# A change to a kernel

A Trainium2 kernel in raw Bass. Each change is traced through the code before it is run; then its result is given, and at the end why.

## The inputs

From the reference program:

~~~python
kernel_name = 'mk_adaln_d1_jaxref_r8_f5c877'
~~~

The reference program's inputs, by name, type and shape:

~~~text
L0_attn_x: float32 [8, 256, 128]
L0_attn_Wq: float32 [16, 128, 64]
L0_attn_Wk: float32 [16, 128, 64]
L0_attn_Wv: float32 [16, 128, 64]
L0_attn_Wp: float32 [1024, 128]
L0_attn_bp: float32 [128]
L0_attn_rel_table: float32 [33, 16]
L0_ffn_Wr: float32 [128, 8]
L0_ffn_br: float32 [8]
L0_ffn_W1: float32 [8, 128, 512]
L0_ffn_b1: float32 [8, 512]
L0_ffn_W2: float32 [8, 512, 128]
L0_ffn_b2: float32 [8, 128]
L0_ffn_gamma: float32 [128]
L0_ffn_beta: float32 [128]
L0_ffn_token_mask: int32 [4, 256]
L0_c: float32 [8, 128]
L0_wmod: float32 [128, 768]
~~~

## The kernel

This version passes the check below. Parts that the changes do not touch are left out, as marked.

~~~python
import concourse.bass as bass
from concourse import mybir
from contextlib import ExitStack
def adaln_attention_moe_kernel(nc, x, Wq, Wk, Wv, Wp, bp, rel_table, Wr, br, W1, b1, W2, b2,
                               gamma, beta, c, wmod, out):
    f32 = mybir.dt.float32
    f32r = mybir.dt.float32r
    bf16 = mybir.dt.bfloat16
    i32 = mybir.dt.int32
    ALU = mybir.AluOpType
    ACT = mybir.ActivationFunctionType
    X = mybir.AxisListType.X
    B, T, C = x.shape
    H, _, D = Wq.shape
    E, _, F = W1.shape
    P = 128
    REL = 16
    NT = B * T // P
    TPB = T // P
    assert (T, C, D, H, TPB) == (256, P, 64, 16, 2)
    CAP = -(-B * T * 5 // (4 * E))
    SLOTS = E * CAP
    TRASH = SLOTS
    NOWHERE = 2 * B * T
    SLOT_TILES = SLOTS // P
    PAIR = 2 * CAP // P
    HALF = CAP % P
    assert 2 * CAP == PAIR * P and 2 * HALF == P
    HG = 4
    NHG = H // HG
    GROUPS = B * NHG
    UNROLL = 2 * NHG
    FT = F // P
    EPS = 1e-5
    NEG = -1e30
    SCALE = float(D) ** -0.5
    BAND = P + T - 1
    BITS = 30
    DIGIT = 3
    ROUNDS = BITS // DIGIT
    CANDS = 2 ** DIGIT - 1
    ROUND_UNROLL = 5
    MODS = 6
    OUT_CHUNKS = 4
    SA, CA, GA, SB, CB, GB = range(MODS)
    ctx = ExitStack()
    with ctx:
        def sb(name, shape, dt=f32, within=ctx):
            return within.enter_context(nc.sbuf_tensor(name, shape, dt))
        def sem(name):
            return ctx.enter_context(nc.semaphore(name))
        mod_dram = nc.dram_tensor("mod_dram", [B, MODS * C], f32, kind="Internal").ap()
        band_dram = nc.dram_tensor("band_dram", [H, BAND], f32, kind="Internal").ap()
        h2_dram = nc.dram_tensor("h2_dram", [B * T, C], f32, kind="Internal").ap()
        ye_dram = nc.dram_tensor("ye_dram", [B * T * 2, C], f32, kind="Internal").ap()
# ... lines 56 to 70 left out
        NEWTON = 3
# ... lines 72 to 88 left out
        ngt_bf = sb("ngt_bf", [P, E], bf16)
        slot_i = sb("slot_i", [P, 3, 2, NT], i32)
        slot_f = sb("slot_f", [P, 2, 2, NT])
        lane_iota = sb("lane_iota", [P, P])
        tile_iota = sb("tile_iota", [P, SLOT_TILES])
        digit = sb("digit", [P, 2, 2, NT])
        held = sb("held", [P, 2, SLOT_TILES])
        token_of = sb("token_of", [P, 2, SLOT_TILES], i32)
        row_of = sb("row_of", [P, SLOT_TILES], i32)
        HI, LO = 0, 1
        attn = ExitStack()
        A_r = sb("A_r", [P, 2, H, C], f32r, attn)
        G_r = sb("G_r", [P, 2, H, C], f32r, attn)
        bias_sb = sb("bias_sb", [P, H, T], f32, attn)
        S2 = sb("S2", [P, 2, HG, P + T], f32, attn)
        rowmin = sb("rowmin", [P, 2, 2 * HG], f32, attn)
        rowsum = sb("rowsum", [P, 2, 2 * HG], f32, attn)
        rowinv = sb("rowinv", [P, 2, 2 * HG], f32, attn)
        oT = sb("oT", [P, T], f32, attn)
        h2_cur = sb("h2_cur", [P, TPB, C], f32, attn)
        h2T = sb("h2T", [P, T], f32, attn)
        stats2 = sb("stats2", [P, TPB, 6], f32, attn)
        mv2 = sb("mv2", [P, TPB, 2], f32, attn)
        nw2 = sb("nw2", [P, 4, TPB], f32, attn)
        gtmp = sb("gtmp", [P, 2, TPB, C], f32, attn)
        h_cur = sb("h_cur", [P, TPB, C], f32, attn)
        hTk = sb("hTk", [P, 2, 2, T], f32r, attn)
        start = ExitStack()
        wqk = sb("wqk", [P, 2, H, D], f32, start)
        wqT = sb("wqT", [P, H // 2, C], f32, start)
        wkT = sb("wkT", [P, H // 2, C], f32, start)
        wmod_sb = sb("wmod_sb", [P, MODS * C], f32, start)
        modrow = sb("modrow", [B, MODS, C], f32, start)
        gsign = sb("gsign", [B, 2, C], f32, start)
        band = sb("band", [H, BAND], f32, start)
        wv = sb("wv", [P, H, D], f32, start)
        wvT = sb("wvT", [P, H // 2, C], f32, start)
        wp_sb = sb("wp_sb", [P, H // 2, C], f32, start)
        start.close()
        h_r = sb("h_r", [P, 2, 2, TPB, C], f32r, attn)
        hTq = sb("hTq", [P, 2, 2, T], f32r, attn)
        kT = sb("kT", [P, 2, 2, HG, T], f32r, attn)
        uT = sb("uT", [P, 2, 2, HG, T], f32r, attn)
        pT0 = sb("pT0", [P, 2, 2, HG, T], f32r, attn)
        pT1 = sb("pT1", [P, 2, 2, HG, P], f32r, attn)
        tabT = sb("tabT", [H, 2 * REL + 1], f32, attn)
        cT = sb("cT", [P, B], f32, attn)
        silu = sb("silu", [P, 3, B], f32, attn)
        attn.close()
        w1_sb = sb("w1_sb", [P, E, F])
        w2_sb = sb("w2_sb", [P, E, FT, C])
        y_got = sb("y_got", [P, NT, 2, C])
        lane_is = sb("lane_is", [P, 2, NT, P], bf16)
        tile_is = sb("tile_is", [P, 2, NT, SLOT_TILES])
        tile_val = sb("tile_val", [P, 2, NT, 2, SLOT_TILES], bf16)
# ... lines 144 to 150 left out
        banks = ctx.enter_context(nc.psum_tensor("banks", [P, 8, 512], f32))
        KU, SP_, TP, OB, AUX, HT0 = (0, 1), (2, 3), (4, 5), 6, 7, 2
        ld_x0 = sem("ld_x0")
        ld_x, ld_w, ld_wp, ld_c, ld_mod, ld_tab, ld_small, ld_bias, st_band = (
            sem(n) for n in ("ld_x", "ld_w", "ld_wp", "ld_c", "ld_mod", "ld_tab", "ld_small",
                             "ld_bias", "st_band"))
        ld_w1, ld_w2 = sem("ld_w1"), sem("ld_w2")
        zero_set, zero_st = sem("zero_set"), sem("zero_st")
        id_set, id_made, band_made = sem("id_set"), sem("id_made"), sem("band_made")
        const_made = sem("const_made")
        silu_exp, silu_made = sem("silu_exp"), sem("silu_made")
        mod_ready, modrow_made, st_mod, ld_mod0, ld_modr = (
            sem(n) for n in ("mod_ready", "modrow_made", "st_mod", "ld_mod0", "ld_modr"))
        wt_ready, wt_high = sem("wt_ready"), sem("wt_high")
        wT_copied, wt_low = sem("wT_copied"), sem("wt_low")
        stats_made, hn_chain = sem("stats_made"), sem("hn_chain")
        hr_high, hr_low, hTk_high, hTq_made = sem("hr_high"), sem("hr_low"), sem("hTk_high"), sem("hTq_made")
        k_high, t_high, u_high = sem("k_high"), sem("t_high"), sem("u_high")
        hn_made = sem("hn_made")
        hcur_made, hT_ready, hT_copied = sem("hcur_made"), sem("hT_ready"), sem("hT_copied")
        k_ready, k_copied = sem("k_ready"), sem("k_copied")
        s_ready, biased, expd, normed = sem("s_ready"), sem("biased"), sem("expd"), sem("normed")
        t_ready, t_copied = sem("t_ready"), sem("t_copied")
        u_ready, u_copied = sem("u_ready"), sem("u_copied")
        o_ready, oT_copied = sem("o_ready"), sem("oT_copied")
        oN_ready, h2_made = sem("oN_ready"), sem("h2_made")
        h2T_ready, h2T_copied = sem("h2T_ready"), sem("h2T_copied")
        lg_ready, lg_copied = sem("lg_ready"), sem("lg_copied")
        inv_made = sem("inv_made")
        dve_chain = sem("dve_chain")
# ... lines 181 to 201 left out
        def both(ap):
            return ap.unsqueeze(1).to_broadcast([P, TPB, C])
        LAG_S, LAG_T, LAG_U, LAG_O = 2, 3, 4, 5
        TRANSPOSES, G_IN_STEP = (0, 1, 2, 3, 8, 9), ((), (8, 9), (10, 11, 12), (13,))
        CONSTS = 9 + CANDS
        W_BANK = (4, 5, 6, 7, 4, 5, 6, 7, 4, 5, 6, 4, 5, 6)
        STEPS = GROUPS + 2 * NHG + 1
        def each_slot_tile(ap):
            return ap.unsqueeze(3).to_broadcast([P, 2, NT, SLOT_TILES])
        def to_output(eng, tensor_tensor, s, scaled, made):
            n = NT // OUT_CHUNKS
            tiles, bs = slice(n * s, n * (s + 1)), slice(n * s // TPB, n * (s + 1) // TPB)
            part = hn[:, tiles, :].rearrange("p (b t) n -> p b t n", t=TPB)
            eng.wait_ge(fin_norm, n * (s + 1))
            tensor_tensor(part, part, ggb[:, bs, :].unsqueeze(2).to_broadcast([P, n // TPB, TPB, C]),
                          op=ALU.mult).then_inc(scaled, 1)
            eng.wait_ge(scaled, s % (OUT_CHUNKS - 1) + 1)
            tensor_tensor(out_sb[:, tiles, :], hn[:, tiles, :], xgb[:, tiles, :], op=ALU.add).then_inc(made, 1)
        def y_tiles(e):
            whole, mid = PAIR // 2, PAIR // 2
            if e % 2 == 0:
                return [(t, 0, P) for t in range(whole)] + [(mid, 0, HALF)]
            return [(mid, HALF, P)] + [(t, 0, P) for t in range(mid + 1, PAIR)]
        def flip(ap):
            return ap.rearrange("p (t n) -> p t n", n=P)[:, :, ::-1]
        def heads_of(q):
            k = (q - 4) if q < 8 else (q - 10)
            return slice(k % 2 + 8 * (k // 2), k % 2 + 8 * (k // 2) + 7, 2)
        class Links:
            def __init__(self, eng, chain, base=0, alone=False):
                self.eng, self.chain, self.count, self.alone = eng, chain, base, alone
            def __call__(self, ins):
                self.count = self.count + 1
                ins.then_inc(self.chain, 1)
                self.eng.wait_ge(self.chain, reached(self.eng, self.count) if self.alone else self.count)
        wait_register = {}
        def reached(eng, value):
            if not isinstance(value, int):
                if eng not in wait_register:
                    wait_register[eng] = eng.alloc_register("reached")
                eng.reg_mov(wait_register[eng], value)
                value = wait_register[eng]
            eng.wait_ge(id_made, 1)
            return value
        def pT_part(r, a, k):
            part = pT1[:, r, a, :, :] if k == 2 else pT0[:, r, a, 2 * k:2 * k + 2, :]
            return part.rearrange("p h t -> p (h t)")
        def w_at(at):
            return at // NHG
        def has(at, lag):
            return 0 <= at - lag < GROUPS
        def attention(eng, step):
            for m in range(UNROLL):
                step(m, m, m // NHG)
            with eng.Fori(1, GROUPS // UNROLL) as i:
                for j in range(UNROLL):
                    step(UNROLL * i + j, UNROLL + j, 2 * i + j // NHG)
            for m in range(GROUPS, STEPS):
                step(m, m, m // NHG)
        @block.sync
        def _(sp):
# ... lines 263 to 278 left out
            sp.dma_start(wv[:, :, :], Wv.rearrange("h c d -> c h d")).then_inc(ld_wp, 16)
            sp.dma_start(wp_sb[:, :, :], Wp.rearrange("(g p) n -> p g n", p=P)).then_inc(ld_wp, 16)
            sp.dma_start(mod[:, 2:, :, :].rearrange("p b a n -> p b (a n)"), mod_dram[2:, :].partition_broadcast(P)
                         ).then_inc(ld_modr, 16)
            for dst, src in ((gamma_bc, gamma), (beta_bc, beta), (br_bc, br)):
                sp.dma_start(dst[:, :], src.partition_broadcast(P)).then_inc(ld_small, 16)
            sp.dma_start(b2_bc[:, :, :], b2.partition_broadcast(P)).then_inc(ld_small, 16)
            sp.dma_start(wr_sb[:, :], Wr).then_inc(ld_small, 16)
# ... lines 287 to 301 left out
            for s in range(OUT_CHUNKS):
                sp.wait_ge(*((out_made, s + 1) if s < OUT_CHUNKS - 1 else (last_made, 1)))
                sp.dma_start(out.rearrange("b (t p) n -> p (b t) n", p=P)[:, n * s:n * (s + 1), :],
                             out_sb[:, n * s:n * (s + 1), :]).then_inc(st_out, 16)
            sp.wait_ge(st_out, 16 * OUT_CHUNKS)
        @block.gpsimd
        def _(pool):
# ... lines 309 to 336 left out
            def input_of(b):
                links = Links(pool, hn_chain, 4 * (b - 1))
                hb, xb = hn[:, 2 * b:2 * b + TPB, :], xr[:, 2 * b:2 * b + TPB, :]
                def each(ap):
                    return ap[:, 2 * b:2 * b + TPB].unsqueeze(2).to_broadcast([P, TPB, C])
                links(t_(hb, xb, each(mv[:, :, 0]), op=ALU.subtract))
                links(t_(hb, hb, each(rstd[:, :]), op=ALU.mult))
                links(t_(hb, hb, both(mod[:, b, CA, :]), op=ALU.mult))
                links(t_(hb, hb, both(mod[:, b, SA, :]), op=ALU.add))
            def step(m, at, w):
                if at == 0:
                    pool.wait_ge(stats_made, 1)
                    pool.wait_ge(ld_mod0, 16)
                if at == 1:
                    pool.wait_ge(ld_modr, 16)
                b = w - 2
                late = w_at(at) >= 2
                links = Links(pool, ln2_pool, LN2_POOL_LINKS * b, alone=True)
                def mods(k):
                    return mod[:, bass.ds(b, 1), k, :].to_broadcast([P, TPB, C])
                if at % NHG == 2 and late:
                    xb = xr[:, bass.ds(2 * b, TPB), :]
                    pool.wait_ge(attn_made, reached(pool, b + 1))
                    links(t_(gtmp[:, 1, :, :], gtmp[:, 0, :, :], mods(GA), op=ALU.mult))
                    t_(xb, xb, gtmp[:, 1, :, :], op=ALU.add).then_inc(x2_made, 1)
                if has(at, LAG_S):
                    n, r = m - LAG_S, at % 2
                    for k, (lo, hi) in enumerate(((0, P), (P, P + T))):
                        pool.wait_ge(inv_made, reached(pool, 2 * n + k + 1))
                        part = S2[:, r, :, lo:hi]
                        t_(part, part, rowinv[:, r, HG * k:HG * k + HG].unsqueeze(2)
                           .to_broadcast([P, HG, hi - lo]), op=ALU.mult).then_inc(normed, 1)
                if at % NHG == 0 and has(at, 0):
                    pool.wait_ge(hT_copied, reached(pool, w + 1))
                    if w_at(at) >= 2:
                        pool.wait_ge(s_ready, reached(pool, 3 * (m - 5) + 3))
                    for k in (HI, LO):
                        nc.gpsimd.tensor_copy(hTq[:, w_at(at) % 2, k, :].rearrange("p (t n) -> p t n", n=P),
                                              flip(hTk[:, w_at(at) % 2, k, :].bitcast(f32))).then_inc(hTq_made, 1)
                if at < B - 1:
                    input_of(at + 1)
                if at == B - 1:
                    nc.gpsimd.memset(hn[:, NT:, :], 0.0).then_inc(hn_chain, 4)
                if at % NHG == 3 and late:
                    links.count = LN2_POOL_LINKS * b + 1
                    pool.wait_ge(h2T_ready, reached(pool, w - 1))
                    pool.wait_ge(norm2_made, reached(pool, b + 1))
                    links(t_(gtmp[:, 1, :, :], gtmp[:, 0, :, :], mods(CB), op=ALU.mult))
                    t_(h2_cur[:, :, :], gtmp[:, 1, :, :], mods(SB), op=ALU.add).then_inc(h2_made, 1)
                    pool.wait_ge(h2_made, reached(pool, b + 2))
                    nc.gpsimd.tensor_copy(hn[:, bass.ds(2 * b, TPB), :], h2_cur[:, :, :]).then_inc(h2_kept, 1)
            attention(pool, step)
            pool.wait_ge(ld_small, 16 * 6)
            def per_batch(ap):
                return ap.unsqueeze(1).to_broadcast([P, B, C])
# ... lines 392 to 423 left out
        def _(act):
            act.dma_start(xr[:, 0:TPB, :], x[0].rearrange("(t p) n -> p t n", p=P)).then_inc(ld_x0, 16)
            act.dma_start(tabT[:, :], rel_table.rearrange("r h -> h r"), allow_slow_non_contiguous=True).then_inc(ld_tab, 16)
            act.dma_start(bp_bc[:, :], bp.partition_broadcast(P)).then_inc(ld_tab, 16)
            act.wait_ge(ld_c, 16)
            nc.scalar.activation(silu[:, 0, :], cT[:, :], ACT.Exp, scale=-1.0).then_inc(silu_exp, 1)
            def weights_out(q):
                act.wait_ge(wt_ready, q + 1)
                src = banks[:, W_BANK[q], :]
                if q in TRANSPOSES:
                    dst = {0: wqT, 1: wkT, 4: wvT}[q // 2][:, 4 * (q % 2):4 * (q % 2) + 4, :]
                    nc.scalar.activation(dst.rearrange("p g n -> p (g n)"), src, ACT.Copy).then_inc(wT_copied, 1)
                else:
                    dst = (A_r if q < 8 else G_r)[:, HI, heads_of(q), :]
                    nc.scalar.activation(dst, src.rearrange("p (g n) -> p g n", g=4), ACT.Copy,
                                         scale=SCALE if q < 8 else 1.0).then_inc(wt_high, 1)
            for q in range(8):
                weights_out(q)
            def step(m, at, w):
                def exps(ks):
                    if not has(at, LAG_S):
                        return
                    n, r = m - LAG_S, at % 2
                    for k in ks:
                        h = k % HG
                        part = S2[:, r, h, P:P + T] if k // HG else S2[:, r, h, 0:P]
                        act.wait_ge(biased, 2 * HG * n + k + 1)
                        nc.scalar.activation(part, part, ACT.Exp, scale=-1.0,
                                             bias=rowmin[:, r, k:k + 1],
                                             accum_out=rowsum[:, r, k:k + 1]).then_inc(expd, 1)
                def t_part(k):
                    if not has(at, LAG_T):
                        return
                    n, r = m - LAG_T, (at - LAG_T) % 2
                    act.wait_ge(t_ready, 3 * n + k + 1)
                    if at - LAG_T >= 2:
                        act.wait_ge(u_ready, 2 * (m - 5) + 2)
                    nc.scalar.activation(pT_part(r, HI, k), banks[:, TP[(3 * (at - LAG_T) + k) % 2], :],
                                         ACT.Copy).then_inc(t_high, 1)
                def u_part(k):
                    if not has(at, LAG_U):
                        return
                    n = m - LAG_U
                    act.wait_ge(u_ready, 2 * n + k + 1)
                    if at - LAG_U >= 2:
                        act.wait_ge(o_ready, m - 5)
                    nc.scalar.activation(uT[:, at % 2, HI, 2 * k:2 * k + 2, :].rearrange("p h t -> p (h t)"),
                                         banks[:, KU[k], :], ACT.Copy).then_inc(u_high, 1)
                exps((0, 1, 2, 3))
                u_part(0)
                exps((4, 5))
                t_part(0)
                u_part(1)
                exps((6, 7))
                t_part(1)
                t_part(2)
                if has(at, 0):
                    for k in range(2):
                        act.wait_ge(k_ready, 2 * m + k + 1)
                        if at >= 2:
                            act.wait_ge(s_ready, 3 * (m - 2) + 3)
                        nc.scalar.activation(
                            kT[:, at % 2, HI, 2 * k:2 * k + 2, :].rearrange("p h t -> p (h t)"),
                            banks[:, KU[k], :], ACT.Copy).then_inc(k_high, 1)
                if at < len(G_IN_STEP):
                    for q in G_IN_STEP[at]:
                        weights_out(q)
                if at % NHG == 0 and 2 <= w_at(at) < B + 2:
                    act.wait_ge(o_ready, m - 4)
                    nc.scalar.activation(oT[:, :].rearrange("p (t n) -> p t n", n=P),
                                         flip(banks[:, OB, 0:T]), ACT.Copy).then_inc(oT_copied, 1)
            attention(act, step)
            act.wait_ge(top_made, 1)
# ... lines 497 to 506 left out
            for t in range(NT):
                if t % n == 0:
                    act.wait_ge(ld_y[t // n], 16)
                nc.scalar.activation(y_got[:, t, 1, :], y_got[:, t, 1, :], ACT.Identity,
                                     scale=rv[:, G2, t:t + 1]).then_inc(fin_gated, 1)
            for t in range(NT):
                if t % n == 0:
                    act.wait_ge(fin_stats, t // n + 1)
                nc.scalar.activation(hn[:, t, :], hn[:, t, :], ACT.Identity, scale=rstd[:, t:t + 1],
                                     bias=rv[:, SPARE, t:t + 1]).then_inc(fin_norm, 1)
        @block.tensor
        def _(pe):
            mm, tr = nc.tensor.matmul, nc.tensor.transpose
            pe.wait_ge(const_made, CONSTS)
            pe.wait_ge(id_made, 1)
            def weights(q):
                if q in TRANSPOSES:
                    pe.wait_ge(ld_w if q < 4 else ld_wp, 32)
                    if q >= 8:
                        pe.wait_ge(wt_low, 2)
                    w_ = wqk[:, q // 2, :, :] if q < 4 else wv[:, :, :]
                elif q < 8:
                    pe.wait_ge(wT_copied, 4)
                else:
                    pe.wait_ge(wT_copied, 6)
                    pe.wait_ge(wt_low, 5 if q == 13 else 4)
                for g in range(4):
                    out_ = banks[:, W_BANK[q], g * P:(g + 1) * P]
                    if q in TRANSPOSES:
                        gg = 4 * (q % 2) + g
                        last = tr(out_, w_[:, 2 * gg:2 * gg + 2, :].rearrange("p h d -> p (h d)"), ident[:, :])
                        continue
                    h = range(H)[heads_of(q)][g]
                    lo = D * (h % 2)
                    l, r = (wkT, wqT) if q < 8 else (wvT, wp_sb)
                    last = mm(out_, l[lo:lo + D, h // 2, :], r[lo:lo + D, h // 2, :], start=True, stop=True)
                last.then_inc(wt_ready, 1)
            pe.wait_ge(silu_made, 1)
            pe.wait_ge(ld_mod, 16)
            for k, (lo, hi) in enumerate(((0, 512), (512, MODS * C))):
                mm(banks[0:B, k, 0:hi - lo], silu[:, 1, :], wmod_sb[:, lo:hi],
                   start=True, stop=True).then_inc(mod_ready, 1)
            for q in range(8):
# ... lines 550 to 553 left out
            last.then_inc(hT_ready, 1)
            def mm3(out_, l, r, start, stop):
                mm(out_, l(HI), r(HI), start=start, stop=False)
                mm(out_, l(HI), r(LO), start=False, stop=False)
                return mm(out_, l(LO), r(HI), start=False, stop=stop)
            def step(m, at, w):
                def scores(k):
                    if not has(at, LAG_S):
                        return
                    n, r, par = m - LAG_S, at % 2, (at - LAG_S) // NHG % 2
# ... lines 564 to 567 left out
                    if at - LAG_S > 0 or k == 2:
                        pe.wait_ge(biased, 8 * n + (-2, 0, 4)[k])
                    tile = 0 if k == 0 else 1
                    mm3(banks[:, SP_[(3 * at + k) % 2], :],
                        lambda a: hTq[:, par, a, tile * P:(tile + 1) * P],
                        lambda a: kT[:, r, a, :, 0:P] if k == 0 else kT[:, r, a, 2 * k - 2:2 * k, :],
                        True, True).then_inc(s_ready, 1)
                def transposed(k):
                    if not has(at, LAG_T):
                        return
                    n, r = m - LAG_T, (at - LAG_T) % 2
                    if k == 0:
                        pe.wait_ge(normed, 2 * n + 2)
                    if at == LAG_T and k < 2:
                        pe.wait_ge(wt_low, 6 + k)
                    if at - LAG_T > 0 or k == 2:
                        pe.wait_ge(t_copied, 3 * n + k - 1)
                    for q in range(4):
                        if k < 2:
                            h, t = 2 * k + q // 2, q % 2
                            src = S2[:, r, h, 0:P] if t == 0 else S2[:, r, h, P:2 * P]
                        else:
                            src = S2[:, r, q, 2 * P:3 * P]
                        last = tr(banks[:, TP[(3 * (at - LAG_T) + k) % 2], q * P:(q + 1) * P], src, ident[:, :])
                    last.then_inc(t_ready, 1)
                def weighted(k):
                    if not has(at, LAG_U):
                        return
                    n, r, par = m - LAG_U, at % 2, (at - LAG_U) // NHG % 2
                    if k == 0:
                        if (at - LAG_U) % NHG == 0:
                            pe.wait_ge(hr_low, w)
                        pe.wait_ge(t_copied, 3 * n + 3)
                    if has(at, 1):
                        pe.wait_ge(k_copied, 2 * (m - 1) + k + 1)
                    else:
                        pe.wait_ge(u_copied, 2 * (m - 5) + k + 1)
                    mm3(banks[:, KU[k], :], lambda a: h_r[:, par, a, 0, :],
                        lambda a: pT0[:, r, a, 2 * k:2 * k + 2, :], True, False)
                    mm3(banks[:, KU[k], :].rearrange("p (h t) -> p h t", h=2)[:, :, P:T],
                        lambda a: h_r[:, par, a, 1, :],
                        lambda a: pT1[:, r, a, 2 * k:2 * k + 2, :], False, True).then_inc(u_ready, 1)
                if at == 2 * NHG - 1:
                    pe.wait_ge(ld_small, 16 * 6)
# ... lines 612 to 617 left out
                transposed(1)
                if at % NHG == 0 and w_at(at) >= 2:
                    pe.wait_ge(h2_made, w - 1)
                    if w_at(at) < B:
                        pe.wait_ge(hT_copied, w + 1)
                    for t in range(TPB):
                        last = tr(banks[:, AUX, t * P:(t + 1) * P], h2_cur[:, t, :], ident[:, :])
                    last.then_inc(h2T_ready, 1)
                if at % NHG == 1 and w_at(at) >= 2:
                    pe.wait_ge(oT_copied, w - 1)
                    pe.wait_ge(lg_copied, w - 1)
                    for t in range(TPB):
                        last = tr(banks[:, AUX, T + t * P:T + (t + 1) * P], oT[:, t * P:(t + 1) * P],
                                  ident[:, :])
                    last.then_inc(oN_ready, 1)
                if has(at, LAG_O):
                    n, r, g = m - LAG_O, (at - LAG_O) % 2, (at - LAG_O) % NHG
                    if at == LAG_O:
                        pe.wait_ge(wt_low, 8)
                    pe.wait_ge(u_copied, 2 * n + 2)
                    if g == 0 and w_at(at) >= 2:
                        pe.wait_ge(oT_copied, w - 1)
                    for j in range(HG):
                        last = mm3(banks[:, OB, 0:T], lambda a: G_r[:, a, HG * g + j, :],
                                   lambda a: uT[:, r, a, j, :], g == 0 and j == 0, g == NHG - 1 and j == HG - 1)
                    last.then_inc(o_ready, 1)
                transposed(2)
                if at % NHG == 2 and w_at(at) < B:
                    pe.wait_ge(hcur_made, w + 2)
                    pe.wait_ge(hT_copied, w + 1)
                    if w_at(at) >= 2:
                        pe.wait_ge(attn_made, w - 1)
                    for t in range(TPB):
                        last = tr(banks[:, AUX, t * P:(t + 1) * P], h_cur[:, t, :], ident[:, :])
                    last.then_inc(hT_ready, 1)
                if has(at, 0):
                    if at % NHG == 0:
                        pe.wait_ge(hT_copied, w + 1)
                    if at == 0:
                        pe.wait_ge(wt_low, 4)
                    for k in range(2):
                        if has(at, LAG_U):
                            pe.wait_ge(u_copied, 2 * (m - LAG_U) + k + 1)
                        elif at >= 1:
                            pe.wait_ge(k_copied, 2 * (m - 1) + k + 1)
                        for j in range(2):
                            last = mm3(banks[:, KU[k], j * T:(j + 1) * T],
                                       lambda a: A_r[:, a, HG * (at % NHG) + 2 * k + j, :],
                                       lambda a: hTk[:, w_at(at) % 2, a, :], True, True)
                        last.then_inc(k_ready, 1)
                if at < len(G_IN_STEP):
                    for q in G_IN_STEP[at]:
                        weights(q)
                if at % NHG == 0 and w_at(at) >= 2:
                    pe.wait_ge(h2T_copied, w - 1)
                    for t in range(TPB):
                        last = mm(banks[:, AUX, T + t * E:T + (t + 1) * E], h2T[:, t * P:(t + 1) * P],
                                  wr_sb[:, :], start=True, stop=True)
                    last.then_inc(lg_ready, 1)
# ... lines 677 to 686 left out
            def prefix(bank, mask):
                out_ = banks[:, bank, 0:NT * E].rearrange("p (t e) -> p t e", e=E)
                last = mm(out_, before_bf[:, :], mask, start=True, stop=False)
                for t in range(NT - 1):
                    last = mm(out_[:, t + 1:, :], ones_bf[:, :],
                              mask[:, t:t + 1, :].to_broadcast([P, NT - 1 - t, E]),
                              start=False, stop=t == NT - 2)
                return last
# ... lines 695 to 709 left out
            def expert_in(q):
                pe.wait_ge(ld_xe[q], 16 * PAIR)
                for k in range(2):
                    if q >= 1:
                        pe.wait_ge(x_copied, 2 * (q - 1) + k + 1)
                    for t in range(4 * k, min(4 * k + 4, PAIR)):
                        last = tr(banks[:, k, (t % 4) * P:(t % 4 + 1) * P], xe_sb[:, q, t, :], ident[:, :])
                    last.then_inc(x_ready, 1)
            def first(e):
                pe.wait_ge(x_copied, 2 * (e // 2) + 2)
                pe.wait_ge(ld_w1, 16)
                for f in range(FT):
                    if e >= 1:
                        pe.wait_ge(gelu_done, FT * (e - 1) + f + 1)
                    mm(banks[:, 2 + f, 0:CAP], w1_sb[:, e, f * P:(f + 1) * P],
                       xeT[:, e // 2, CAP * (e % 2):CAP * (e % 2 + 1)],
                       start=True, stop=True).then_inc(f_ready, 1)
            def second(e):
                pe.wait_ge(gelu_done, FT * (e + 1))
                pe.wait_ge(ld_w2, 16)
                if e >= 2:
                    pe.wait_ge(y_copied, 2 * (e - 2) + 2)
                for k, (tile, first_row, end_row) in enumerate(y_tiles(e)):
                    lo = tile * P + first_row - CAP * (e % 2)
                    for f in range(FT):
                        last = mm(banks[first_row:end_row, 6 + e % 2, k * C:(k + 1) * C],
                                  gT[:, e % 2, f, lo:lo + end_row - first_row], w2_sb[:, e, f, :],
                                  start=f == 0, stop=f == FT - 1)
                last.then_inc(y_ready, 1)
# ... lines 739 to 746 left out
        def _(dve):
            v = nc.vector
            link = Links(dve, dve_chain)
            def rsqrt_ops(out_, z, a, var, variance):
                stt, ts = v.scalar_tensor_tensor, v.tensor_scalar
                yield lambda: ts(var, variance, EPS, None, op0=ALU.add)
                yield lambda: ts(a.bitcast(i32), var.bitcast(i32), 1, None, op0=ALU.logical_shift_right)
                yield lambda: ts(z.bitcast(i32), a.bitcast(i32), -1.0, float(0x5f3759df),
                                 op0=ALU.mult, op1=ALU.add)
                for k in range(NEWTON):
                    yield lambda k=k: stt(a, z, 0.25 ** k, z, op0=ALU.mult, op1=ALU.mult)
                    yield lambda: v.tensor_tensor(a, a, var, op=ALU.mult)
                    yield lambda: stt(z, a, -3.0, z, op0=ALU.add, op1=ALU.mult)
                yield lambda: ts(out_, z, (-0.5) ** NEWTON, None, op0=ALU.mult)
            def rsqrt(linked, out_, var, n):
                for op in rsqrt_ops(out_, nwt[:, 1, 0:n], nwt[:, 2, 0:n], nwt[:, 0, 0:n], var):
                    linked(op())
# ... lines 764 to 783 left out
            def statistics(lo, hi, out_):
                for t in range(lo, hi):
                    last = v.bn_stats(stats[:, t, :], xr[:, t, :])
                link(last)
                for t in range(lo, hi):
                    last = v.bn_aggr(mv[:, t, :], stats[:, t, :])
                link(last)
                rsqrt(link, out_, mv[:, lo:hi, 1], hi - lo)
            dve.wait_ge(ld_x0, 16)
            dve.wait_ge(ld_x, 16)
            statistics(0, NT, rstd_all[:, :])
            v.tensor_copy(rstd[:, :], rstd_all[:, :]).then_inc(stats_made, 1)
            def weight_low(q):
                dve.wait_ge(wt_high, q - 3 if q < 8 else q - 5)
                half = A_r if q < 8 else G_r
                v.scalar_tensor_tensor(half[:, LO, heads_of(q), :],
                                       banks[:, W_BANK[q], :].rearrange("p (g n) -> p g n", g=4),
                                       SCALE if q < 8 else 1.0, half[:, HI, heads_of(q), :].bitcast(f32),
                                       op0=ALU.mult, op1=ALU.subtract).then_inc(wt_low, 1)
            dve.wait_ge(ld_mod0, 16)
            for t in range(TPB):
                last = v.tensor_scalar(hn[:, t, :], xr[:, t, :], mv[:, t, 0:1], rstd_all[:, t:t + 1],
                                       op0=ALU.subtract, op1=ALU.mult)
            link(last)
            link(v.tensor_tensor(hn[:, 0:TPB, :], hn[:, 0:TPB, :], both(mod[:, 0, CA, :]), op=ALU.mult))
            v.tensor_tensor(h_cur[:, :, :], hn[:, 0:TPB, :], both(mod[:, 0, SA, :]), op=ALU.add
                            ).then_inc(hcur_made, 1)
            for q in range(4, 8):
                weight_low(q)
            dve.wait_ge(hT_ready, 1)
            v.tensor_copy(hTk[:, 0, HI, :], banks[:, HT0, 0:T]).then_inc(hTk_high, 1)
            dve.wait_ge(hTk_high, 1)
            v.tensor_tensor(hTk[:, 0, LO, :], banks[:, HT0, 0:T], hTk[:, 0, HI, :].bitcast(f32),
                            op=ALU.subtract).then_inc(hT_copied, 1)
            def ln2_ops(b):
                yield lambda: [v.bn_stats(stats2[:, t, :], xr[:, bass.ds(2 * b + t, 1), :]) for t in range(TPB)][-1]
                yield lambda: [v.bn_aggr(mv2[:, t, :], stats2[:, t, :]) for t in range(TPB)][-1]
                yield from rsqrt_ops(nw2[:, 1, :], nw2[:, 1, :], nw2[:, 2, :], nw2[:, 3, :], mv2[:, :, 1])
                yield lambda: [v.tensor_scalar(gtmp[:, 0, t, :], xr[:, bass.ds(2 * b + t, 1), :],
                                               mv2[:, t, 0:1], nw2[:, 1, t:t + 1],
                                               op0=ALU.subtract, op1=ALU.mult) for t in range(TPB)][-1]
            LN2_OPS = 7 + 3 * NEWTON
            ln2_left = {}
            def ln2(at, w, count=1):
                if at % NHG < 2 or w_at(at) < 2:
                    return
                b, key = w - 2, at // NHG
                if key not in ln2_left:
                    ln2_left[key] = list(ln2_ops(b))
                for _ in range(count):
                    done = LN2_OPS - len(ln2_left[key])
                    if done == LN2_OPS:
                        return
                    if done == 0:
                        dve.wait_ge(x2_made, reached(dve, b + 1))
                    else:
                        dve.wait_ge(ln2_dve, reached(dve, (LN2_OPS - 1) * b + done))
                    last = ln2_left[key].pop(0)()
                    last.then_inc(norm2_made if done == LN2_OPS - 1 else ln2_dve, 1)
            def step(m, at, w):
                def bias(k):
                    if not has(at, LAG_S):
                        return
                    n, r, g = m - LAG_S, at % 2, (at - LAG_S) % NHG
                    if at - LAG_S >= 2 and k == 0:
                        dve.wait_ge(t_ready, 3 * (m - 4) + 3)
                    bank = SP_[(3 * at + k) % 2]
                    dve.wait_ge(s_ready, reached(dve, 3 * n + k + 1))
                    if k == 0:
                        parts = [(banks[:, bank, h * P:(h + 1) * P], S2[:, r, h, 0:P],
                                  bias_sb[:, HG * g + h, P:T], h) for h in range(HG)]
                    else:
                        parts = [(banks[:, bank, (h % 2) * T:(h % 2 + 1) * T], S2[:, r, h, P:P + T],
                                  bias_sb[:, HG * g + h, :], HG + h) for h in (2 * k - 2, 2 * k - 1)]
                    for src, dst, row, col in parts:
                        v.tensor_tensor_reduce(out=dst, in0=src, in1=row, scale=-1.0, scalar=3e38,
                                               op0=ALU.add, op1=ALU.min,
                                               accum_out=rowmin[:, r, col:col + 1]).then_inc(biased, 1)
                def low(dst, src, high):
                    return v.tensor_tensor(dst, src, high.bitcast(f32), op=ALU.subtract)
                def t_low(k):
                    if not has(at, LAG_T):
                        return
                    n, r = m - LAG_T, (at - LAG_T) % 2
                    dve.wait_ge(t_high, 3 * n + k + 1)
                    low(pT_part(r, LO, k), banks[:, TP[(3 * (at - LAG_T) + k) % 2], :], pT_part(r, HI, k)
                        ).then_inc(t_copied, 1)
                def u_low(k):
                    if not has(at, LAG_U):
                        return
                    dve.wait_ge(u_high, 2 * (m - LAG_U) + k + 1)
                    part = [uT[:, at % 2, a, 2 * k:2 * k + 2, :].rearrange("p h t -> p (h t)") for a in (HI, LO)]
                    low(part[LO], banks[:, KU[k], :], part[HI]).then_inc(u_copied, 1)
                def inverse(k):
                    if not has(at, LAG_S):
                        return
                    n, r, part = m - LAG_S, at % 2, slice(HG * k, HG * k + HG)
                    dve.wait_ge(expd, 2 * HG * n + HG * (k + 1))
                    v.reciprocal(rowinv[:, r, part], rowsum[:, r, part]).then_inc(inv_made, 1)
                new = at % NHG == 2 and w_at(at) < B
                par = (w_at(at) + 1) % 2
                if new:
                    dve.wait_ge(hn_chain, 4 * (w + 1))
                    dve.wait_ge(hT_ready, w + 1)
                    dve.wait_ge(hr_low, w + 1)
# ... lines 889 to 894 left out
                bias(1)
                ln2(at, w)
                if at % NHG == 1 and has(at, 0):
                    if w_at(at) >= 2:
                        dve.wait_ge(u_ready, 2 * (m - 6) + 2)
                    v.tensor_copy(h_r[:, w_at(at) % 2, HI, :, :], h_cur[:, :, :]).then_inc(hr_high, 1)
                bias(2)
                ln2(at, w)
                if at % NHG == 1 and has(at, 0):
                    dve.wait_ge(hr_high, w + 1)
                    low(h_r[:, w_at(at) % 2, LO, :, :], h_cur[:, :, :], h_r[:, w_at(at) % 2, HI, :, :]
                        ).then_inc(hr_low, 1)
                u_low(0)
                ln2(at, w)
                t_low(0)
                ln2(at, w)
                inverse(0)
                u_low(1)
                ln2(at, w)
                t_low(1)
                if at % NHG == 0 and w_at(at) >= 2:
                    dve.wait_ge(h2T_ready, w - 1)
                    v.tensor_copy(h2T[:, :], banks[:, AUX, 0:T]).then_inc(h2T_copied, 1)
                ln2(at, w)
                inverse(1)
                if at % NHG == 1 and w_at(at) >= 2:
                    dve.wait_ge(oN_ready, w - 1)
                    v.tensor_tensor(gtmp[:, 0, :, :],
                                    banks[:, AUX, T:2 * T].rearrange("p (t n) -> p t n", t=TPB),
                                    both(bp_bc[:, :]), op=ALU.add).then_inc(attn_made, 1)
                t_low(2)
                ln2(at, w)
                if new:
                    dve.wait_ge(hT_ready, w + 2)
                    if w_at(at) >= 1:
                        dve.wait_ge(hTq_made, 2 * w)
                        dve.wait_ge(k_ready, 2 * (m - 3) + 2)
                    v.tensor_copy(hTk[:, par, HI, :], banks[:, AUX, 0:T]).then_inc(hTk_high, 1)
                if has(at, 0):
                    for k in range(2):
                        dve.wait_ge(k_high, 2 * m + k + 1)
                        part = [kT[:, at % 2, a, 2 * k:2 * k + 2, :].rearrange("p h t -> p (h t)")
                                for a in (HI, LO)]
                        low(part[LO], banks[:, KU[k], :], part[HI]).then_inc(k_copied, 1)
                        ln2(at, w)
                ln2(at, w, LN2_OPS if at % NHG == 3 else 1)
                if new:
                    dve.wait_ge(hTk_high, w + 2)
                    low(hTk[:, par, LO, :], banks[:, AUX, 0:T], hTk[:, par, HI, :]).then_inc(hT_copied, 1)
                if at < len(G_IN_STEP):
                    for q in G_IN_STEP[at]:
                        if q not in TRANSPOSES:
                            weight_low(q)
                if at % NHG == 0 and w_at(at) >= 2:
                    dve.wait_ge(lg_ready, w - 1)
                    v.tensor_tensor(lg[:, bass.ds(2 * (w - 2), TPB), :],
                                    banks[:, AUX, T:T + TPB * E].rearrange("p (t e) -> p t e", t=TPB),
                                    br_bc[:, :].unsqueeze(1).to_broadcast([P, TPB, E]),
                                    op=ALU.add).then_inc(lg_copied, 1)
            attention(dve, step)
            dve.wait_ge(lg_copied, B + 1)
            dve.wait_ge(h2_kept, B)
            dve.wait_ge(const_made, CONSTS)
            def r(k):
                return rt[:, k, :, :]
            def tok(k):
                return rv[:, k, :]
            def tok_e(k):
                return rv[:, k, :].unsqueeze(2).to_broadcast([P, NT, E])
            def best_expert(src, m_, oh):
                link(v.tensor_reduce(tok(m_), src, axis=X, op=ALU.max))
                link(v.tensor_tensor(r(SCORE), src, tok_e(m_), op=ALU.is_equal))
                link(v.tensor_tensor(r(TMP), r(SCORE), r(LOWFIRST), op=ALU.mult))
                link(v.tensor_reduce(tok(BEST), r(TMP), axis=X, op=ALU.max))
                link(v.tensor_tensor(r(oh), r(TMP), tok_e(BEST), op=ALU.is_equal))
# ... lines 970 to 982 left out
            SEARCH_LINKS = 5
# ... lines 984 to 1021 left out
            def twice(k):
                return rt[:, k:k + 1, :, :].to_broadcast([P, 2, NT, E])
# ... lines 1024 to 1075 left out
            def chunk_sums(s):
# ... lines 1077 to 1087 left out
                dve.wait_ge(fin_gated, n * (s + 1))
                v.tensor_tensor(hn[:, part, :], hn[:, part, :], y_got[:, part, 1, :], op=ALU.add).then_inc(fin_main, 1)
                yield
                dve.wait_ge(fin_main, 4 * s + 2)
# ... lines 1092 to 1104 left out
            def chunk_rstd(s):
                part = slice(n * s, n * (s + 1))
                ops = list(rsqrt_ops(rstd[:, part], nwt[:, 1, part], nwt[:, 2, part], nwt[:, 0, part], mv[:, part, 1]))
                dve.wait_ge(fin_main, 4 * s + 4)
                for k, op in enumerate(ops):
                    op().then_inc(fin_chain, 1)
                    yield
                    dve.wait_ge(fin_chain, len(ops) * s + k + 1)
                v.scalar_tensor_tensor(rv[:, SPARE, part], mv[:, part, 0], -1.0, rstd[:, part],
                                       op0=ALU.mult, op1=ALU.mult).then_inc(fin_stats, 1)
                yield
# ... lines 1116 to 1123 left out
_INS = ['L0_attn_x', 'L0_attn_Wq', 'L0_attn_Wk', 'L0_attn_Wv', 'L0_attn_Wp', 'L0_attn_bp',
        'L0_attn_rel_table', 'L0_ffn_Wr', 'L0_ffn_br', 'L0_ffn_W1', 'L0_ffn_b1', 'L0_ffn_W2',
        'L0_ffn_b2', 'L0_ffn_gamma', 'L0_ffn_beta', 'L0_c', 'L0_wmod']
_OUTS = [((8, 256, 128), 'float32')]
def kernel(**inputs):
# ... lines 1129 to 1134 left out
    for name in _INS:
        a = _np.ascontiguousarray(inputs[name])
        arrays[f"in_{name}_dram"] = a
        args.append(nc.dram_tensor(f"in_{name}_dram", a.shape, _mybir.dt.from_np(a.dtype), kind="ExternalInput").ap())
    for i, (shape, dtype) in enumerate(_OUTS):
        dt = _mybir.dt.from_np(_np.dtype(dtype))
        args.append(nc.dram_tensor(f"out_{i}_dram", shape, dt, kind="ExternalOutput").ap())
# ... lines 1142 to 1146 left out
~~~

## The check

Each version is built for the chip and then run in the instruction-level simulator with its race detector on. The run must end, and the outputs must be finite and agree with the reference within bounds. A version can fail by a data race, a semaphore race, a deadlock, NaN or inf, wrong values, a read of memory that it has not written, or a refusal by the build. The simulator fills memory that was never written with NaN and refuses most reads of bytes that still belong to an earlier tile.

## Change 1, to the kernel above

~~~diff
--- before.py
+++ after.py
@@ -98,7 +98,7 @@
         HI, LO = 0, 1
         attn = ExitStack()
         A_r = sb("A_r", [P, 2, H, C], f32r, attn)
-        G_r = sb("G_r", [P, 2, H, C], f32r, attn)
+        G = sb("G", [P, H, C], f32, attn)
         bias_sb = sb("bias_sb", [P, H, T], f32, attn)
         S2 = sb("S2", [P, 2, HG, P + T], f32, attn)
         rowmin = sb("rowmin", [P, 2, 2 * HG], f32, attn)
@@ -113,6 +113,7 @@
         gtmp = sb("gtmp", [P, 2, TPB, C], f32, attn)
         h_cur = sb("h_cur", [P, TPB, C], f32, attn)
         hTk = sb("hTk", [P, 2, 2, T], f32r, attn)
+        wp_sb = sb("wp_sb", [P, H // 2, C], f32, attn)
         start = ExitStack()
         wqk = sb("wqk", [P, 2, H, D], f32, start)
         wqT = sb("wqT", [P, H // 2, C], f32, start)
@@ -123,12 +124,11 @@
         band = sb("band", [H, BAND], f32, start)
         wv = sb("wv", [P, H, D], f32, start)
         wvT = sb("wvT", [P, H // 2, C], f32, start)
-        wp_sb = sb("wp_sb", [P, H // 2, C], f32, start)
         start.close()
         h_r = sb("h_r", [P, 2, 2, TPB, C], f32r, attn)
         hTq = sb("hTq", [P, 2, 2, T], f32r, attn)
         kT = sb("kT", [P, 2, 2, HG, T], f32r, attn)
-        uT = sb("uT", [P, 2, 2, HG, T], f32r, attn)
+        uT = sb("uT", [P, 2, HG, T], f32, attn)
         pT0 = sb("pT0", [P, 2, 2, HG, T], f32r, attn)
         pT1 = sb("pT1", [P, 2, 2, HG, P], f32r, attn)
         tabT = sb("tabT", [H, 2 * REL + 1], f32, attn)
@@ -162,10 +162,10 @@
         mod_ready, modrow_made, st_mod, ld_mod0, ld_modr = (
             sem(n) for n in ("mod_ready", "modrow_made", "st_mod", "ld_mod0", "ld_modr"))
         wt_ready, wt_high = sem("wt_ready"), sem("wt_high")
-        wT_copied, wt_low = sem("wT_copied"), sem("wt_low")
+        wT_copied, wt_low, g_copied = sem("wT_copied"), sem("wt_low"), sem("g_copied")
         stats_made, hn_chain = sem("stats_made"), sem("hn_chain")
         hr_high, hr_low, hTk_high, hTq_made = sem("hr_high"), sem("hr_low"), sem("hTk_high"), sem("hTq_made")
-        k_high, t_high, u_high = sem("k_high"), sem("t_high"), sem("u_high")
+        k_high, t_high = sem("k_high"), sem("t_high")
         hn_made = sem("hn_made")
         hcur_made, hT_ready, hT_copied = sem("hcur_made"), sem("hT_ready"), sem("hT_copied")
         k_ready, k_copied = sem("k_ready"), sem("k_copied")
@@ -434,9 +434,9 @@
                     dst = {0: wqT, 1: wkT, 4: wvT}[q // 2][:, 4 * (q % 2):4 * (q % 2) + 4, :]
                     nc.scalar.activation(dst.rearrange("p g n -> p (g n)"), src, ACT.Copy).then_inc(wT_copied, 1)
                 else:
-                    dst = (A_r if q < 8 else G_r)[:, HI, heads_of(q), :]
+                    dst = A_r[:, HI, heads_of(q), :] if q < 8 else G[:, heads_of(q), :]
                     nc.scalar.activation(dst, src.rearrange("p (g n) -> p g n", g=4), ACT.Copy,
-                                         scale=SCALE if q < 8 else 1.0).then_inc(wt_high, 1)
+                                         scale=SCALE if q < 8 else 1.0).then_inc(wt_high if q < 8 else g_copied, 1)
             for q in range(8):
                 weights_out(q)
             def step(m, at, w):
@@ -467,8 +467,8 @@
                     act.wait_ge(u_ready, 2 * n + k + 1)
                     if at - LAG_U >= 2:
                         act.wait_ge(o_ready, m - 5)
-                    nc.scalar.activation(uT[:, at % 2, HI, 2 * k:2 * k + 2, :].rearrange("p h t -> p (h t)"),
-                                         banks[:, KU[k], :], ACT.Copy).then_inc(u_high, 1)
+                    nc.scalar.activation(uT[:, at % 2, 2 * k:2 * k + 2, :].rearrange("p h t -> p (h t)"),
+                                         banks[:, KU[k], :], ACT.Copy).then_inc(u_copied, 1)
                 exps((0, 1, 2, 3))
                 u_part(0)
                 exps((4, 5))
@@ -529,7 +529,9 @@
                     pe.wait_ge(wT_copied, 4)
                 else:
                     pe.wait_ge(wT_copied, 6)
-                    pe.wait_ge(wt_low, 5 if q == 13 else 4)
+                    pe.wait_ge(wt_low, 4)
+                    if q == 13:
+                        pe.wait_ge(g_copied, 1)
                 for g in range(4):
                     out_ = banks[:, W_BANK[q], g * P:(g + 1) * P]
                     if q in TRANSPOSES:
@@ -579,7 +581,7 @@
                     if k == 0:
                         pe.wait_ge(normed, 2 * n + 2)
                     if at == LAG_T and k < 2:
-                        pe.wait_ge(wt_low, 6 + k)
+                        pe.wait_ge(g_copied, 2 + k)
                     if at - LAG_T > 0 or k == 2:
                         pe.wait_ge(t_copied, 3 * n + k - 1)
                     for q in range(4):
@@ -633,13 +635,13 @@
                 if has(at, LAG_O):
                     n, r, g = m - LAG_O, (at - LAG_O) % 2, (at - LAG_O) % NHG
                     if at == LAG_O:
-                        pe.wait_ge(wt_low, 8)
+                        pe.wait_ge(g_copied, 4)
                     pe.wait_ge(u_copied, 2 * n + 2)
                     if g == 0 and w_at(at) >= 2:
                         pe.wait_ge(oT_copied, w - 1)
                     for j in range(HG):
-                        last = mm3(banks[:, OB, 0:T], lambda a: G_r[:, a, HG * g + j, :],
-                                   lambda a: uT[:, r, a, j, :], g == 0 and j == 0, g == NHG - 1 and j == HG - 1)
+                        last = mm(banks[:, OB, 0:T], G[:, HG * g + j, :], uT[:, r, j, :],
+                                  start=g == 0 and j == 0, stop=g == NHG - 1 and j == HG - 1)
                     last.then_inc(o_ready, 1)
                 transposed(2)
                 if at % NHG == 2 and w_at(at) < B:
@@ -794,11 +796,10 @@
             statistics(0, NT, rstd_all[:, :])
             v.tensor_copy(rstd[:, :], rstd_all[:, :]).then_inc(stats_made, 1)
             def weight_low(q):
-                dve.wait_ge(wt_high, q - 3 if q < 8 else q - 5)
-                half = A_r if q < 8 else G_r
-                v.scalar_tensor_tensor(half[:, LO, heads_of(q), :],
+                dve.wait_ge(wt_high, q - 3)
+                v.scalar_tensor_tensor(A_r[:, LO, heads_of(q), :],
                                        banks[:, W_BANK[q], :].rearrange("p (g n) -> p g n", g=4),
-                                       SCALE if q < 8 else 1.0, half[:, HI, heads_of(q), :].bitcast(f32),
+                                       SCALE, A_r[:, HI, heads_of(q), :].bitcast(f32),
                                        op0=ALU.mult, op1=ALU.subtract).then_inc(wt_low, 1)
             dve.wait_ge(ld_mod0, 16)
             for t in range(TPB):
@@ -868,12 +869,6 @@
                     dve.wait_ge(t_high, 3 * n + k + 1)
                     low(pT_part(r, LO, k), banks[:, TP[(3 * (at - LAG_T) + k) % 2], :], pT_part(r, HI, k)
                         ).then_inc(t_copied, 1)
-                def u_low(k):
-                    if not has(at, LAG_U):
-                        return
-                    dve.wait_ge(u_high, 2 * (m - LAG_U) + k + 1)
-                    part = [uT[:, at % 2, a, 2 * k:2 * k + 2, :].rearrange("p h t -> p (h t)") for a in (HI, LO)]
-                    low(part[LO], banks[:, KU[k], :], part[HI]).then_inc(u_copied, 1)
                 def inverse(k):
                     if not has(at, LAG_S):
                         return
@@ -904,12 +899,10 @@
                     dve.wait_ge(hr_high, w + 1)
                     low(h_r[:, w_at(at) % 2, LO, :, :], h_cur[:, :, :], h_r[:, w_at(at) % 2, HI, :, :]
                         ).then_inc(hr_low, 1)
-                u_low(0)
                 ln2(at, w)
                 t_low(0)
                 ln2(at, w)
                 inverse(0)
-                u_low(1)
                 ln2(at, w)
                 t_low(1)
                 if at % NHG == 0 and w_at(at) >= 2:
@@ -941,10 +934,6 @@
                 if new:
                     dve.wait_ge(hTk_high, w + 2)
                     low(hTk[:, par, LO, :], banks[:, AUX, 0:T], hTk[:, par, HI, :]).then_inc(hT_copied, 1)
-                if at < len(G_IN_STEP):
-                    for q in G_IN_STEP[at]:
-                        if q not in TRANSPOSES:
-                            weight_low(q)
                 if at % NHG == 0 and w_at(at) >= 2:
                     dve.wait_ge(lg_ready, w - 1)
                     v.tensor_tensor(lg[:, bass.ds(2 * (w - 2), TPB), :],
~~~

### Trace

1. Hunks in order.
- `G_r` f32r [P,2,H,C] becomes `G` f32 [P,H,C].
- `wp_sb` moves from the `start` stack to `attn`, ahead of `start`.
- `uT` loses its HI/LO axis and becomes f32.
- Semaphore `g_copied` is added, and `u_high` removed.
- ACT `weights_out` for q≥10 writes `G` and increments `g_copied`.
- ACT `u_part` writes `uT` and increments `u_copied`.
- PE `weights`: `wt_low` 4, plus `g_copied` 1 for q=13.
- PE `transposed` at step 3 waits `g_copied` 2+k.
- PE output product waits `g_copied` 4, and one `mm` replaces `mm3`.
- DVE `weight_low` keeps only q 4..7; `u_low`, its two calls and the G loop go.

2. PSUM reuse by weights. `W_BANK` gives q=10 bank 6, q=11 bank 4, q=12 bank 5, q=13 bank 6. q=13 overwrites bank 6 after `g_copied` 1, which is the copy of q=10. q=10 itself follows q=6, whose low part is covered by `wt_low` 4. q=11 and q=12 follow transposes 8 and 9, covered by `wT_copied` 6. These hold.

3. Banks at the start of attention. At at=3, `transposed(0)` writes TP bank 4, needing q=11 drained: `g_copied` 2. `transposed(1)` writes bank 5, needing q=12: `g_copied` 3. At at=5 the output product writes bank 6, needing q=13: `g_copied` 4. All increments come from ACT in order, one each for q=10,11,12,13. The counts match.

4. `u_copied` from ACT. At step m, `u_part(k)` waits `u_ready` 2(m-4)+k+1 and increments to the same number. For m=4 the values are 1 and 2; the output product at m=5 waits 2*0+2 = 2. At m=8 n=4 gives 9 and 10, and step 9 waits 10. The key product in step m waits `u_copied` 2(m-4)+k+1 before rewriting KU[k], so the only reader, ACT, is done. In the tail `weighted` waits 2(m-5)+k+1, which is the previous group. No cycle: ACT needs `weighted`, and `weighted` needs `k_copied` of the previous step.

5. `uT` slot reuse. Group n=m-4 replaces group m-6 and waits `o_ready` m-5, meaning groups 0..m-6 are finished. For at=6 the wait is `o_ready` 1. The slot on the reading side, (at-5)%2, matches the parity written at the step before. Closed by `act.wait_ge(o_ready, m - 5)`.

6. Operands. `mm` with f32 `G` and f32 `uT` into 256 fp32 columns of bank 6 uses one dtype for both and stays in a bank. Start is set on g=0, j=0 only, and stop on g=3, j=3. Nothing else clears that group, since in the attention steps only the output product and q=10, q=13 write bank 6. Legal.

7. Overlay of the `start` region. Does the smaller `uT` shift a tensor onto live bytes? Offsets are per partition from the first byte after `wp_sb`:
- `wqk` 8192 → 0..8192
- `wqT` 4096 → 12288; `wkT` 4096 → 16384
- `wmod_sb` 3072 → 19456; `modrow` 3072 → 22528
- `gsign` 1024 → 23552
- `band` 383*4 = 1532 → 25084 (25088 if padded to 32)
- `wv` 4096 → 29184
- `wvT` 4096 → 29184..33280.

After `start.close()` the same bytes are handed out again: `h_r` 4096 → 4096, `hTq` 4096 → 8192, `kT` 16384 → 24576, `uT` 2*4*256*4 = 8192 → 32768, `pT0` 16384 → 32768..49152.

8. Before the change `uT` ended at 40960, above the old end of `start`, 37376. `pT0` then overlapped nothing. Now `pT0` begins at 32768 while `wvT` ends at 33280. Row `wvT[:, 7, :]` is exactly 29184+7*512 = 32768..33280, which is also `pT0[:, 0, HI, 0, 0:128]`. Without padding the ranges still share 508 bytes.

9. When is `wvT[:, 7, :]` last read? `weights(12)` uses heads 8,10,12,14, and head 14 reads row 7 on partitions 0..63 in step 2. `weights(13)` uses `heads_of(13)` = slice(9,16,2), heads 9,11,13,15; head 15 has lo=64 and h//2=7, so it reads `wvT[64:128, 7, :]`. `G_IN_STEP[3]` = (13,), placed at the end of PE step 3.

10. When is `pT0` first written? ACT at at=3, `t_part(0)`: n=0, r=(3-3)%2=0, wait `t_ready` 1, no `u_ready` wait because at-LAG_T is 0. It writes `pT0[:, 0, HI, 0:2, :]` on all 128 partitions, bytes 32768..34816. `t_ready` 1 comes from PE `transposed(0)` of step 3, which does not need `weights(13)`.

11. Is this write unordered with the read, or ordered before it? Following the chain: ACT `t_part(0)` increments `t_high`; DVE `t_low(0)` waits `t_high` 1 and increments `t_copied`; PE `transposed(2)` of step 3 waits `t_copied` 3*0+2-1 = 1. `transposed(2)` stands earlier in the step than the `G_IN_STEP` loop. So the overwrite is complete before `weights(13)` issues on every schedule. The race detector has an ordered write-then-read here.

12. Other pairs on these bytes. The head 14 read in step 2 precedes `transposed(0)` on PE; matmuls finish in program order according to the Trainium skill's TensorE page, and `t_ready` carries that to ACT. The next write of `pT0[:,0,HI]` is at at=5 behind `u_ready` 2, from PE step 4, after `weights(13)`. The `wvT` write by ACT q=9 reached PE through `wT_copied` 6, before `t_ready`. No race in this neighbourhood.

13. Consequence. Head 15's product takes softmax probabilities in place of Wv transposed. The bytes are written and finite, so no NaN arises. `G[:, 15, :]` becomes unrelated to Wv@Wp; every batch's attention output then has a wrong head 15, which enters x, the second normalization and the router scores, where the top-two choice may change too. That is a large error, far above rounding.

14. Remaining places. `wp_sb` now has private bytes in `attn` until `attn.close()`. The loads of `w1_sb` and `w2_sb` over that region are in left-out lines and cannot be judged. `uT` still covers `wv` and most of `wvT`; its first write at at=4 waits `u_ready` 1 from PE step 4, after `weights(13)`. The removed DVE waits on `u_high` guarded only reads and writes that are gone.

15. Weighing: counts, banks and operands hold. The single fault is the 512-byte overlap of `pT0` with the last row of `wvT`, certain on every schedule and ordered by semaphores, so neither race nor hang is expected. A refusal as another tensor's bytes is possible, but the bytes are initialized and plain memory of a closed raw tensor. The forecast is finite, wrong values.

Verdict before the run: it gives wrong values (chance of passing: 5 in 100).

### Result

The version read memory that it had not written, or went out of bounds.

~~~text
RuntimeError: Attempt to read data for sbuf tensor wvT (id: 69) accessed memory that's potentially conflicting with
  - pT0 (line 49, 
~~~

## Trying a fix

Steps 8 to 11 found it: the message, cut after `pT0`, names `wvT` as read tensor and `pT0` as claimant. A repair can keep `pT0` off `wvT`; putting `wv`, last read at step 1, at the end keeps the smaller `uT`.

~~~diff
--- before.py
+++ after.py
@@ -123,6 +123,6 @@
         gsign = sb("gsign", [B, 2, C], f32, start)
         band = sb("band", [H, BAND], f32, start)
+        wvT = sb("wvT", [P, H // 2, C], f32, start)
         wv = sb("wv", [P, H, D], f32, start)
-        wvT = sb("wvT", [P, H // 2, C], f32, start)
         start.close()
         h_r = sb("h_r", [P, 2, 2, TPB, C], f32r, attn)
~~~

`wvT` now ends at 29184, above `kT` at 24576 and under `uT` alone, first written at step 4. `pT0` covers only 512 bytes of `wv`, read last by `weights(9)` in step 1 and ordered through `t_ready`. No size or count changes. The remaining risk is hidden: smaller `G` shifts the tensors under `w2_sb` and `y_got`, whose left-out loads likely wait for attention's end. A pass is likely. Chance of passing: 84 in 100.

The patched version passed the check.

The pass confirms that no read of `wvT` meets a later tensor's bytes and bears out the order of `wv`'s last reads before `pT0`. It cures the fault, though the patched version was not run on a chip. It adds no wait and gives up no line of the change. A 512-byte spacer ahead of `pT0` would also separate the ranges. The forecast's worry over the loads into `w2_sb` and `y_got` rested on left-out lines; no fault showed there.

## Why change 1 failed

The message shows the rule, which is of the kind stated under The check: most reads of bytes that another tensor has taken over are refused. Where no old tenant is written again, two stacks that share bytes are safe only while each old tenant's last read of the shared bytes comes before the new tenant's first write to them.

A chip would be harmed. By the printed waits, head 15 of `G` would be built from attention probabilities (not run).

In the passing kernel these bytes lay under slot 1 of `uT`, first written in step 5 behind `u_ready`, after `weights(13)`.

The trace in hindsight. The trace found the fault; step 15 chose the wrong class. It says: "A refusal as another tensor's bytes is possible, but the bytes are initialized and plain memory of a closed raw tensor." That assumes overwritten bytes may be read through the old name. The stated check refuses "most reads of bytes that still belong to an earlier tile", and the run shows that raw tensors from `nc.sbuf_tensor` are tracked by owner as well.

With the write already ordered before the read, the refusal comes before any output can be compared. Step 13's wrong head 15 describes a run that ignores ownership, not the first failure in the simulator. Step 6 counts only the attention steps for bank 6; `W_BANK` also gives it to q=2 and q=6 before them, and the experts' `second` writes it after them, so its conclusion about the group stands.

To carry over. When a buffer in a region shared by two lifetimes changes its size or place, recompute the offset of every buffer placed after it, and on the bytes that two tenants share compare the new one's first write with the old one's last read. If the write comes first and the old one is not written again before that read, forecast for most reads the simulator's ownership refusal, not wrong values.
